# A change to a kernel

A Trainium2 kernel in raw Bass. Each change is traced through the code before it is run; then its result is given, and at the end why.

## The inputs

The reference program's inputs, by name, type and shape:

~~~text
x: float32 [6250, 32]
src: int32 [200000]
dst: int32 [200000]
edge_attr_3: float32 [200000, 3]
edge_weight1: float32 [200000, 1]
L0_gnn_stn1_w: float32 [125, 1, 64]
L0_gnn_stn1_b: float32 [64]
L0_gnn_stn2_w: float32 [125, 64, 64]
L0_gnn_stn2_b: float32 [64]
L0_gnn_stn3_w: float32 [64, 64]
L0_gnn_stn3_b: float32 [64]
L0_gnn_stn4_w: float32 [64, 3]
L0_gnn_stn4_b: float32 [3]
L0_gnn_conv_w: float32 [125, 32, 32]
L0_gnn_conv_b: float32 [32]
L1_gnn_W1: float32 [96, 32]
L1_gnn_b1: float32 [32]
L1_gnn_W2: float32 [32, 32]
L1_gnn_b2: float32 [32]
L1_gnn_W3: float32 [32, 32]
L1_gnn_b3: float32 [32]
L1_gnn_W4: float32 [32, 32]
L1_gnn_b4: float32 [32]
~~~

## The kernel

This version passes the check below. Parts that the changes do not touch are left out, as marked.

~~~python
from contextlib import ExitStack
import numpy as np
import concourse.bass as bass
from concourse import mybir
F32 = mybir.dt.float32
F16 = mybir.dt.float16
BF16 = mybir.dt.bfloat16
I32 = mybir.dt.int32
U32 = mybir.dt.uint32
ALU = mybir.AluOpType
ACT = mybir.ActivationFunctionType
AX = mybir.AxisListType.X
PE, DVE, ACTE, POOL = (mybir.EngineType.PE, mybir.EngineType.DVE, mybir.EngineType.Activation,
                       mybir.EngineType.Pool)
ds = bass.ds
P = 128
# ... lines 17 to 26 left out
KS, K3 = 5, 125
CH = 16
# ... lines 29 to 47 left out
HB = NBLK // 2
# ... lines 49 to 52 left out
ROWS, COLS = HI + NA, 64 + ND1
# ... lines 54 to 65 left out
class Steps:
    def __init__(self, eng, sem, base=0, turns=None):
        self.eng, self.sem, self.base, self.n, self.turns = eng, sem, base, 0, turns
    def add(self, ins):
        ins.then_inc(self.sem, 1)
        self.n += 1
    def wait(self):
        self.eng.wait_ge(self.sem, self.base + self.n)
        if self.turns is not None:
            self.eng.sem_inc(self.turns, 1)
    def do(self, ins):
        self.add(ins)
        self.wait()
# ... lines 79 to 106 left out
        def sb(name, shape, dt=F32, ctx=root):
            return ctx.enter_context(nc.sbuf_tensor(name, shape, dt))
# ... lines 109 to 118 left out
        g.sb, g.sem = sb, sem
        g.spare = sb("spare", [1, 2 * DEEP])
        def open_sent(pool, sent, at=0):
# ... lines 122 to 144 left out
        g.before = sb("before", [P, P], F16)
# ... lines 146 to 179 left out
            g.edges = sb("edges", [P, NT, EDGE_W], F32, c)
# ... lines 181 to 185 left out
def sort_edges(g, c, x, src, dst, attr, wt):
    nc, sem = g.nc, g.sem
    sb = lambda n, s, d=F32: g.sb(n, s, d, c)
# ... lines 189 to 199 left out
    HALF = STEP // 2
# ... lines 201 to 210 left out
        for q, (bank, at) in enumerate(cells):
# ... lines 212 to 229 left out
    with nc.Block() as block:
# ... lines 231 to 283 left out
        def _(dve):
# ... lines 285 to 303 left out
            st.wait()
            st.do(dve.scalar_tensor_tensor(row_no[:, :], of_b[:, :], -float(HI), g.nodecol[:, 0:1], ALU.mult, ALU.add))
            st.add(dve.tensor_scalar(pick_b[:, :], g.iotaf[:, 0:NA], row_b[:, :], None, ALU.is_equal))
            st.add(dve.tensor_scalar(shift_b[:, :], g.iotaf[0:NA, 0:P], float(HI), g.nodecol[0:NA, 0:1],
                                     ALU.subtract, ALU.is_equal))
# ... lines 309 to 366 left out
    with nc.Block() as block:
# ... lines 368 to 379 left out
        def _(dve):
# ... lines 381 to 396 left out
            st.add(dve.tensor_scalar(tiles_i[:, :], tiles[:, :], float(P - 1), None, ALU.add))
            st.add(dve.tensor_copy(node[:, :], node_i[:, :]))
            st.do(dve.tensor_scalar(group_i[:, :], degree[:, :], float(GSLOT - 1), None, ALU.add))
            st.add(dve.tensor_scalar(tiles_i[:, :], tiles_i[:, :], 7, None, ALU.logical_shift_right))
            st.add(dve.tensor_scalar(beyond[:, :], node[:, :], float(N), FAR, ALU.is_ge, ALU.mult))
            st.do(dve.tensor_scalar(group_i[:, :], group_i[:, :], 4, None, ALU.logical_shift_right))
            st.add(dve.tensor_copy(tiles[:, :], tiles_i[:, :]))
            st.add(dve.tensor_scalar(cum[:, :], node[:, :], float(N), None, ALU.is_lt))
# ... lines 405 to 410 left out
            st.do(dve.tensor_tensor(first[:, :], cum[:, :], groups[:, :], ALU.subtract))
# ... lines 412 to 415 left out
            st.add(dve.tensor_tensor(tiles[:, :], cum_b[:, :], tiles[:, :], ALU.subtract))
# ... lines 417 to 419 left out
            st.add(dve.tensor_scalar(start_b[:, 0, 64:64 + ND], tiles[:, :], float(P), None, ALU.mult))
            st.do(dve.scalar_tensor_tensor(start_all[:, 0, 0:64], first[:, :], float(GSLOT), beyond[:, :], ALU.mult, ALU.add))
# ... lines 422 to 438 left out
            st.add(dve.tensor_scalar(count_b[:, :], count_b[:, :], float(NBUCK - 1), None, ALU.min))
            st.do(dve.tensor_scalar(count_a[:, :], count_a[:, :], float(NA - 1), None, ALU.min))
            st.do(dve.scalar_tensor_tensor(count_b[:, :], count_a[:, :], float(16 - ND), count_b[:, :],
# ... lines 442 to 524 left out
    with nc.Block() as block:
        @block.sync
        def _(sp):
            with sp.Fori(0, STEPS // 2) as i:
                for half in range(2):
                    k = i * 2 + half
                    sp.wait_ge(s_row_free, k + 1)
                    for kind in range(2):
                        sp.dma_start(rows[:, half, kind, :],
                                     g.hi_rows[kind:kind + 1, ds(k * STEP, STEP), :].rearrange("o t e -> o (t e)")
                                     .to_broadcast([P, STEP * P])).then_inc(s_row[half], 16)
                    for kind, first, n in ((0, 0, HI), (1, HI, NA)):
                        sp.dma_start(rows_both[first:first + n, half, :],
                                     g.hi_rows[kind:kind + 1, ds(k * STEP, STEP), :].rearrange("o t e -> o (t e)")
# ... lines 539 to 543 left out
        def _(dve):
            dve.sem_inc(s_row_free, 2)
            def alike(out, of, column, k):
                return dve.tensor_tensor(out, of.rearrange("p (t e) -> p t e", t=STEP),
                                         column[:, ds(k * STEP, STEP)].unsqueeze(2).to_broadcast([P, STEP, P]),
# ... lines 549 to 551 left out
            def hots(k, half, filled):
# ... lines 553 to 560 left out
                st.wait()
# ... lines 562 to 565 left out
            def places(i, r):
# ... lines 567 to 574 left out
                st.wait()
# ... lines 576 to 583 left out
                st.add(dve.scalar_tensor_tensor(idx[:, r, :], low_i[:, 0:STEP], float(NTS), high_i[:, 0:STEP],
                                                ALU.mult, ALU.add))
                st.do(dve.scalar_tensor_tensor(idx_b[:, ds(k * STEP, STEP)], low_i[:, STEP:2 * STEP], float(NT),
# ... lines 587 to 597 left out
        def _(act):
            def step(i, r, follows):
# ... lines 600 to 602 left out
                for first, n, kept in ((0, 64, of_s), (64, ND1, of_b)):
                    last = act.activation(by_tile(table[0:ROWS, half, :, :])[:, :, :, first:first + n],
                                          by_tile(acc[0:ROWS, :, 0:HALF * COLS])[:, :, :, first:first + n], ACT.Copy,
                                          scale=kept[0:ROWS, :])
                last.then_inc(s_table, 1)
                act.wait_ge(s_sent[r], i * (STEP * 16) + 16)
                act.activation(stage[:, r, :, :], row_of[:, ds(k * STEP, STEP), :], ACT.Copy).then_inc(s_stage, 1)
            all_steps(act, step)
        @block.tensor
        def _(pe):
# ... lines 613 to 615 left out
            def step(i, r, follows):
# ... lines 617 to 622 left out
                for q, (bank, at) in enumerate(cells):
# ... lines 624 to 647 left out
def group_tables(g, c, ptr):
    nc, sem = g.nc, g.sem
    sb = lambda n, s, d=F32: g.sb(n, s, d, c)
# ... lines 651 to 661 left out
    with nc.Block() as block:
        @block.sync
        def _(sp):
            for b, (c0, n) in enumerate(blocks):
                sp.dma_start(by_chunk[0:n, b, :],
                             g.group_node[c0 * P:(c0 + n) * P, :].rearrange("(c j) o -> c (j o)", j=P)).then_inc(s_in, 16)
            with nc.allow_non_contiguous_dma(reason="one value for a node"):
                sp.dma_start(g.rdeg[:, :], g.degrees.rearrange("(b p) o -> p (b o)", p=P)).then_inc(s_in, 16)
        @block.vector
        def _(dve):
# ... lines 672 to 675 left out
            for b, (c0, n) in enumerate(blocks):
# ... lines 677 to 682 left out
            for b, (c0, n) in enumerate(blocks):
# ... lines 684 to 689 left out
            for b, (c0, n) in enumerate(blocks):
# ... lines 691 to 701 left out
            st.do(dve.scalar_tensor_tensor(g.node_in[:, :], ptr[:, 1, 0:NCK], -float(P), node[:, :], ALU.mult, ALU.add))
        @block.tensor
        def _(pe):
            pe.wait_ge(s_last, 1)
            for b, (c0, n) in enumerate(blocks):
# ... lines 707 to 710 left out
            for b, (c0, n) in enumerate(blocks):
# ... lines 712 to 715 left out
            for b, (c0, n) in enumerate(blocks):
# ... lines 717 to 720 left out
class HatBuffers:
    def __init__(self, knots, pos, ramp, hats, outer, mask):
        self.knots, self.pos, self.ramp = knots, pos, ramp
        self.hats, self.outer, self.mask = hats, outer, mask
def hat_buffers(sb, tiles, sides):
    return HatBuffers(knots=sb("knots", [P, KS - 1]), pos=sb("pos", [P, tiles, 3]),
                      ramp=sb("ramp", [P, tiles * 3, KS + 1]),
                      hats=sb("hats", [P, tiles * 3, KS]), outer=sb("outer", [P, tiles, KS * KS]),
                      mask=sb("hat_mask", [P, tiles, sides, KS]))
def spline_hats(dve, st, v, tiles):
    ramp = v.ramp[:, :, :]
    shape = [P, tiles * 3, KS - 1]
    st.do(dve.scalar_tensor_tensor(ramp[:, :, 1:KS],
                                   v.pos[:, :, :].rearrange("p t d -> p (t d)").unsqueeze(2).to_broadcast(shape),
                                   float(KS - 1), v.knots[:, :].unsqueeze(1).to_broadcast(shape),
                                   ALU.mult, ALU.subtract))
    st.do(dve.tensor_scalar(ramp[:, :, 1:KS - 1], ramp[:, :, 1:KS - 1], 1.0, None, ALU.min))
    st.do(dve.tensor_scalar(ramp[:, :, 2:KS], ramp[:, :, 2:KS], 0.0, None, ALU.max))
    st.do(dve.tensor_tensor(v.hats[:, :, :], ramp[:, :, 0:KS], ramp[:, :, 1:KS + 1], ALU.subtract))
    hat = v.hats[:, :, :].rearrange("p (t d) k -> p t d k", d=3)
    st.add(dve.tensor_tensor(v.outer[:, :, :].rearrange("p t (a b) -> p t a b", a=KS),
                             hat[:, :, 0, :].unsqueeze(3).to_broadcast([P, tiles, KS, KS]),
                             hat[:, :, 1, :].unsqueeze(2).to_broadcast([P, tiles, KS, KS]), ALU.mult))
    return hat[:, :, 2, :]
def set_hats(dve, st, v):
    st.add(dve.memset(v.ramp[:, :, 0:1], 1.0))
    st.add(dve.memset(v.ramp[:, :, KS:KS + 1], 0.0))
    for n in range(KS - 1):
        st.add(dve.memset(v.knots[:, n:n + 1], float(n)))
    st.wait()
class Sending:
    def __init__(self, g, c, tag):
        sb = lambda n, s, d=F32: g.sb(f"{tag}_{n}", s, d, c)
# ... lines 754 to 757 left out
def bring_edges(g, sp, v, turns):
    rows = g.edge_rows.rearrange("(p t) w -> p t w", p=P)
    idx = g.edge_idx.rearrange("(p t) -> p t", p=P)
    with sp.Fori(0, turns) as i:
        for r in range(DEEP):
            k = i * DEEP + r
            sp.wait_ge(v.s_sent[r], i * (STEP * 16) + 16)
            sp.dma_start(v.rows[:, r, :, :], rows[:, ds(k * STEP, STEP), :]).then_inc(v.s_in[r], 16)
            sp.dma_start(v.idx[:, r, :], idx[:, ds(k * STEP, STEP)]).then_inc(v.s_in[r], 16)
# ... lines 767 to 778 left out
def add_nodes(dve, g, part, total, k, width):
    (block,) = load_values(g.nc, DVE, g.base[0:1, ds(k, 1)], NBLK - 2)
    at = total[:, :, :].rearrange("p b f -> p (b f)")[:, ds(block * width, 2 * width)]
    return dve.tensor_tensor(at, at, part, ALU.add)
def first_conv(g, c, stn1_w, stn1_b):
    nc, sem = g.nc, g.sem
    sb = lambda n, s, d=F32: g.sb(n, s, d, c)
# ... lines 786 to 790 left out
    offsets, away = sbl("knot_offsets", [P, 5]), sbl("middle_knot_distance", [P, 2, CH, 3])
    sides = sbl("hat_sides", [P, 2, 2, CH * 3, 2])
    hats, outer, mask = sbl("hats", [P, 2, CH * 3, KS]), sbl("outer", [P, CH, KS * KS]), sbl("hat_mask", [P, CH, KS])
# ... lines 794 to 798 left out
    s_edges, s_w, s_dve, s_set = sem("s_edges"), sem("s_w1"), sem("s_dve_d"), sem("s_set_d")
    s_away, s_hats = sem("s_middle_knot_distance"), sem("s_hats")
    s_basis, s_sum, s_out, s_hot, s_node, s_added = (sem(n) for n in (
        "s_basis", "s_group_sums", "s_group_sums_out", "s_node_hot", "s_node_sums", "s_nodes_added"))
# ... lines 803 to 805 left out
        for half in range(2):
# ... lines 807 to 810 left out
        for half in range(2):
            chunk(LOOP - 1, half, False, True)
    with ExitStack() as c_ps:
        pa = c_ps.enter_context(nc.psum_tensor("pa1", [P, 2, 512], F32))
        pn = c_ps.enter_context(nc.psum_tensor("pn1", [P, 2, 512], F32))
        with nc.Block() as block:
            @block.sync
            def _(sp):
                sp.dma_start(g.edges[:, 0:NTS, :], g.slots.rearrange("(p t) w -> p t w", p=P)).then_inc(s_edges, 16)
                sp.wait_ge(s_set, 1)
# ... lines 821 to 828 left out
            def _(dve):
# ... lines 830 to 832 left out
                st.add(dve.memset(g.edges[:, NTS:, :], 0.0))
                st.add(dve.memset(basis[:, :, :, K3:KB], 0.0))
                st.do(dve.memset(members[:, :, :], 0.0))
                st.do(dve.tensor_scalar(low[:, 0:GT], g.iotaf[:, 0:GT], float(GSLOT), g.nodecol[:, 0:1],
                                        ALU.mult, ALU.subtract))
                st.do(dve.tensor_scalar(low[:, GT:2 * GT], low[:, 0:GT], 0.0, None, ALU.is_le))
                st.do(dve.tensor_scalar(low[:, 2 * GT:3 * GT], low[:, 0:GT], -float(GSLOT), None, ALU.is_gt))
# ... lines 840 to 842 left out
                for n, value in enumerate((1.0, -3.0, -2.0, 2.0, 4.0)):
                    st.add(dve.memset(offsets[:, n:n + 1], value))
                st.wait()
                dve.sem_inc(s_set, 1)
                dve.wait_ge(s_edges, 16)
                BASE, S = st.n, 3
                def make_basis(k, half):
                    st = Steps(dve, s_dve, k * S + BASE)
                    dve.wait_ge(s_hats, k + 1)
                    st.do(dve.tensor_tensor(hats[:, half, :, 1:KS:2], sides[:, half, 0, :, :], sides[:, half, 1, :, :],
                                            ALU.min))
                    hat = hats[:, half, :, :].rearrange("p (t d) k -> p t d k", d=3)
                    st.add(dve.tensor_tensor(outer[:, :, :].rearrange("p t (a b) -> p t a b", a=KS),
                                             hat[:, :, 0, :].unsqueeze(3).to_broadcast([P, CH, KS, KS]),
                                             hat[:, :, 1, :].unsqueeze(2).to_broadcast([P, CH, KS, KS]), ALU.mult))
                    st.do(dve.tensor_tensor(mask[:, :, :], hat[:, :, 2, :],
                                            g.edges[:, ds(k * CH, CH), 4].unsqueeze(2).to_broadcast([P, CH, KS]),
                                            ALU.mult))
                    dve.wait_ge(s_sum, k + 1)
                    dve.tensor_tensor(basis[:, half, :, 0:K3].rearrange("p t (a b) -> p t a b", b=KS),
                                      outer[:, :, :].unsqueeze(3).to_broadcast([P, CH, KS * KS, KS]),
                                      mask[:, :, :].unsqueeze(2).to_broadcast([P, CH, KS * KS, KS]),
                                      ALU.mult).then_inc(s_basis, 1)
                    dve.wait_ge(s_basis, k + 3)
                    assert st.n == S
                def node_hot(k, half):
                    dve.wait_ge(s_node, k + 1)
                    dve.tensor_scalar(hot[:, half, :], g.iotaf[:, 0:2 * P], g.node_in[:, ds(k, 1)], None,
                                      ALU.is_equal).then_inc(s_hot, 1)
                def add(k, half):
                    dve.wait_ge(s_node, k + 3)
                    dve.wait_ge(s_added, k + 1)
                    add_nodes(dve, g, pn[:, half, 0:2 * KB], total, k, KB).then_inc(s_added, 1)
# ... lines 876 to 889 left out
            def _(act):
                def make_hats(k, half):
                    act.wait_ge(s_basis, k + 1)
                    at = g.edges[:, ds(k * CH, CH), 0:3]
                    hat = hats[:, half, :, :].rearrange("p (t d) k -> p t d k", d=3)
                    side = sides[:, half, :, :, :].rearrange("p s (t d) n -> p s t d n", d=3)
                    slope = float(KS - 1)
                    act.activation(away[:, half, :, :], at, ACT.Abs, bias=offsets[:, 2:3], scale=slope).then_inc(s_away, 1)
                    act.activation(hat[:, :, :, 0], at, ACT.Relu, bias=offsets[:, 0:1], scale=-slope)
                    act.activation(hat[:, :, :, 4], at, ACT.Relu, bias=offsets[:, 1:2], scale=slope)
                    act.activation(side[:, 0, :, :, 0], at, ACT.Copy, scale=slope)
                    act.activation(side[:, 1, :, :, 0], at, ACT.Relu, bias=offsets[:, 3:4], scale=-slope)
                    act.activation(side[:, 0, :, :, 1], at, ACT.Relu, bias=offsets[:, 2:3], scale=slope)
                    act.activation(side[:, 1, :, :, 1], at, ACT.Identity, bias=offsets[:, 4:5], scale=-slope)
                    act.wait_ge(s_away, k + 1)
                    act.activation(hat[:, :, :, 2], away[:, half, :, :], ACT.Relu, bias=offsets[:, 0:1],
                                   scale=-1.0).then_inc(s_hats, 1)
                def chunk(i, half, first, last):
                    k = i * 2 + half
                    if not last:
                        make_hats(k + 2, half)
# ... lines 911 to 913 left out
                act.wait_ge(s_set, 1)
                act.wait_ge(s_edges, 16)
                for k in range(2):
                    make_hats(k, k)
                all_chunks(act, chunk)
            @block.tensor
            def _(pe):
# ... lines 921 to 924 left out
                pe.sem_inc(s_basis, 2)
                pe.wait_ge(s_set, 1)
                def group_sums(k, half):
                    pe.wait_ge(s_basis, k + 3)
# ... lines 929 to 961 left out
    with ExitStack() as c_ps:
# ... lines 963 to 965 left out
        with nc.Block() as block:
# ... lines 967 to 1003 left out
            def _(dve):
                st = Steps(dve, s_dve2)
                st.do(dve.tensor_copy(dst_i[:, :], g.edges[:, 0:NTS, 3]))
# ... lines 1007 to 1037 left out
def second_conv(g, c, w_dram):
    nc, sem = g.nc, g.sem
    sb = lambda n, s, d=F32: g.sb(f"c2_{n}", s, d, c)
    sm = lambda n: sem(f"s_c2_{n}")
    width = H
    KP = P // width
    HALF = CH // 2
# ... lines 1045 to 1048 left out
    v = hat_buffers(sb, HALF, 1)
# ... lines 1050 to 1055 left out
    outer = sb("products", [K3, 2, width, P])
# ... lines 1057 to 1059 left out
    s_w, s_set, s_dve = sm("w"), sm("set"), sm("dve")
    s_near = [[sm(f"near_sent{h}{r}") for r in range(ROUNDS)] for h in range(2)]
    s_kept_h, s_away = sm("near_h_kept"), [sm(f"near_h_out{h}") for h in range(2)]
    s_idx, s_tick, s_pe_turn = sm("idx"), sm("turns"), sm("pe_turns")
    s_basis, s_outer, s_kept, s_used = sm("basis"), sm("outer"), sm("outer_kept"), sm("outer_used")
    s_turned, s_fold, s_y = sm("out_turned"), sm("out_folded"), sm("y")
    s_hot, s_node, s_added = sm("node_hot"), sm("node_sums"), sm("nodes_added")
    pa = c.enter_context(nc.psum_tensor("c2_pa", [P, 4, 512], F32))
    py = c.enter_context(nc.psum_tensor("c2_py", [P, 512], F32))
    pf = c.enter_context(nc.psum_tensor("c2_pf", [P, 512], F32))
    pn = c.enter_context(nc.psum_tensor("c2_pn", [P, 512], F32))
    by_round = outer[:, :, :, :].rearrange("p h f (j r s) -> p h r j s f", r=4, s=2)
    def all_chunks(eng, chunk):
        for half in range(2):
# ... lines 1074 to 1077 left out
        for half in range(2):
            chunk(LOOP - 1, half, False, True)
    near_rows = g.near_h.rearrange("(p t) f -> p t f", p=P)
    with nc.Block() as block:
        @block.sync
        def _(sp):
            sp.wait_ge(s_set, 1)
            sp.dma_start(weights[:, :, :], w_dram).then_inc(s_w, 16)
            with sp.Fori(0, LOOP) as i:
                for half in range(2):
                    k = i * 2 + half
                    sp.wait_ge(s_kept_h, k + 1)
                    sp.dma_start(near_rows[:, ds(k * CH, CH), :], near_h[:, half, :, :]).then_inc(s_away[half], 16)
            for half in range(2):
                sp.wait_ge(s_away[half], LOOP * 16 + 16)
        @block.gpsimd
        def _(pool):
            def fetch(i, half):
                k = i * 2 + half
                pool.wait_ge(s_basis, k * 2 + 2)
# ... lines 1098 to 1108 left out
        def _(dve):
# ... lines 1110 to 1117 left out
            def take_index(k, half):
                dve.tensor_copy(idx[:, half, :], g.edges[:, ds(k * CH, CH), 3]).then_inc(s_idx, 1)
            set_hats(dve, st, v)
            dve.sem_inc(s_set, 1)
            dve.sem_inc(s_outer, 2 * ROUNDS)
            dve.sem_inc(s_basis, 4)
            for h in range(2):
                dve.sem_inc(s_away[h], 16)
                take_index(h, h)
            PART = 7
            BASE, S = st.n, 2 * PART
            def make_basis(k, half, loads, part):
                st = Steps(dve, s_dve, k * S + BASE + (S - PART if part else 0))
                at = g.edges[:, ds(k * CH + part * HALF, HALF), :]
                tiles = slice(part * HALF, (part + 1) * HALF)
                st.do(dve.tensor_copy(v.pos[:, :, :], at[:, :, 0:3]))
                hat_z = spline_hats(dve, st, v, HALF)
                st.do(dve.tensor_tensor(real[:, :, :], at[:, :, 4].unsqueeze(2).to_broadcast([P, HALF, 2]),
                                        side[:, :].unsqueeze(1).to_broadcast([P, HALF, 2]), ALU.mult))
                dve.wait_ge(s_outer, k * ROUNDS + (2 * part + 2 + ROUNDS))
                dve.tensor_tensor(basis[:, part, :, :].rearrange("p t (a b) -> p t a b", b=KS),
                                  v.outer[:, :, :].unsqueeze(3).to_broadcast([P, HALF, KS * KS, KS]),
                                  hat_z.unsqueeze(2).to_broadcast([P, HALF, KS * KS, KS]), ALU.mult)
                for r in (2 * part, 2 * part + 1):
                    dve.wait_ge(s_near[half][r], loads * (TR * 16))
                dve.wait_ge(s_away[half], loads * 16)
                kept = dve.tensor_copy(near_h[:, half, tiles, :], near[:, half, tiles, H:H + F])
                if part:
                    kept.then_inc(s_kept_h, 1)
                    take_index(k + 2, half)
                dve.tensor_tensor(apart[:, part, :, :, :],
                                  near[:, half, tiles, 0:width].unsqueeze(2).to_broadcast([P, HALF, 2, width]),
                                  real[:, :, :].unsqueeze(3).to_broadcast([P, HALF, 2, width]),
                                  ALU.mult).then_inc(s_basis, 1)
                dve.wait_ge(s_basis, k * 2 + (part + 5))
            def add(k):
                dve.wait_ge(s_node, k + 1)
                dve.wait_ge(s_added, k + 1)
                add_nodes(dve, g, pn[:, 0:2 * width], total, k, width).then_inc(s_added, 1)
            def chunk(i, half, first, last):
# ... lines 1158 to 1162 left out
                dve.tensor_scalar(hot[:, :], g.iotaf[:, 0:2 * P], g.node_in[:, ds(k, 1)], None,
# ... lines 1164 to 1166 left out
            for k in range(2):
                for part in range(2):
                    make_basis(k, k, 1, part)
# ... lines 1170 to 1200 left out
        def _(pe):
# ... lines 1202 to 1204 left out
            pe.wait_ge(s_set, 1)
            pe.wait_ge(s_w, 16)
            def outer_products(k, half, rnd, loads):
                if rnd % 2 == 0:
                    pe.wait_ge(s_basis, k * 2 + (rnd // 2 + 5))
# ... lines 1210 to 1218 left out
            def weigh(k, half, rnd):
# ... lines 1220 to 1222 left out
                for f in range(rnd * width // ROUNDS, (rnd + 1) * width // ROUNDS):
                    n = f % KP
                    last = pe.matmul(py[n * width:(n + 1) * width, 0:P], weights[:, f, :], outer[:, half, f, :],
# ... lines 1226 to 1255 left out
def shift_network(g, c, stn2_b, stn3_w, stn3_b, stn4_w, stn4_b):
    nc, sem = g.nc, g.sem
    sb = lambda n, s, d=F32: g.sb(n, s, d, c)
# ... lines 1259 to 1289 left out
    with ExitStack() as c1:
# ... lines 1291 to 1293 left out
        with nc.Block() as block:
            @block.sync
            def _(sp):
                with nc.allow_non_contiguous_dma(reason="a bias column"):
# ... lines 1298 to 1327 left out
            def _(act):
                act.wait_ge(s_w, 64)
                for n in range(NG):
                    act.wait_ge(s_tr, n + 1)
                    act.activation(hT[:, n * 512:(n + 1) * 512], pt[0:H, n % 2, :], ACT.Copy).then_inc(s_hT, 1)
                    if n:
                        act.wait_ge(s_d3, n)
                        act.activation(h3[:, (n - 1) * 512:n * 512], pd[0:H, (n - 1) % 2, :], ACT.Identity,
                                       bias=b3[:, :]).then_inc(s_h3, 1)
                act.wait_ge(s_d3, NG)
                act.activation(h3[:, (NG - 1) * 512:NG * 512], pd[0:H, (NG - 1) % 2, :], ACT.Identity,
                               bias=b3[:, :]).then_inc(s_h3, 1)
# ... lines 1340 to 1358 left out
def third_conv(g, c, w_dram):
    nc, sem = g.nc, g.sem
    sb = lambda n, s, d=F32: g.sb(f"c3_{n}", s, d, c)
    sm = lambda n: sem(f"s_c3_{n}")
    KP = P // F
    HALF = CH // 2
    ROUNDS, TR = 4, CH // 4
    LOOP = NCK // 2
# ... lines 1367 to 1373 stand in the diff
    near, bits = sb("near", [P, 2, CH, F]), sb("lane_bits", [P, 3], I32)
    sending = Sending(g, c, "c3")
    outer = sb("products", [K3, 2, F, P])
    fold = sb("fold", [P, F])
    turned, y = sb("group_out_turned", [P, P]), sb("group_out", [P, F])
    hot = sb("node_hot", [P, 2 * P])
    own_idx = sb("own_idx", [P, DEEP], U32)
    own, own_wide, own_pos = sb("own_shift", [P, 2, 4]), sb("own_wide", [P, CH, 3]), sb("own_pos", [P, CH, 3])
# ... lines 1382 to 1384 left out
    hot_hi, num_hi = sb("dst_hot_hi", [P, 2, CH, HB], F16), sb("dst_num_hi", [P, CH, HB], F16)
    chosen, moved = sb("t_chosen", [P, CH, HB, 3]), sb("t_of_dst", [P, CH, 3])
    s_w, s_set, s_dve = sm("w"), sm("set"), sm("dve")
    s_back, s_row, s_own = ([sm(f"{n}{h}") for h in range(2)] for n in ("near_in", "dst_rows", "own_shifts_sent"))
    s_own_idx = sm("own_idx")
    s_tick, s_pe_turn = sm("turns"), sm("pe_turns")
    s_basis, s_outer, s_kept, s_used = sm("basis"), sm("outer"), sm("outer_kept"), sm("outer_used")
    s_turned, s_fold, s_y = sm("out_turned"), sm("out_folded"), sm("y")
# ... lines 1393 to 1398 stand in the diff
    small = c.enter_context(nc.psum_tensor("c3_small", [P, 512], F32))
    pf, pn, ps = small[:, 0:F], small[:, F:3 * F], small[:, 3 * F:3 * F + CH * 3]
    by_round = outer[:, :, :, :].rearrange("p h f (j r s) -> p h r j s f", r=4, s=2)
    TAIL = 4
    def all_chunks(eng, chunk):
        for half in range(2):
            chunk(0, half, half == 0, NCK)
# ... lines 1406 to 1413 left out
    with nc.Block() as block:
        @block.sync
        def _(sp):
            sp.wait_ge(s_set, 1)
            sp.dma_start(weights[:, :, :], w_dram).then_inc(s_w, 16)
            def dst_rows(k, half):
                sp.dma_start(rows[:, half, :], g.dst_rows[ds(k * CH, CH), :].rearrange("t e -> (t e)").unsqueeze(0)
                             .to_broadcast([P, CH * P])).then_inc(s_row[half], 16)
            def four_chunks(i, last):
                for n in range(DEEP):
# ... lines 1424 to 1427 left out
                    sp.wait_ge(s_basis, k * 2 + 2)
                    sp.dma_start(near[:, n % 2, :, :], near_rows[:, ds(k * CH, CH), :]).then_inc(s_back[n % 2], 16)
                    sp.wait_ge(sending.s_sent[n], i * (STEP * 16) + 16)
                    step = i * DEEP + (EARLY + n)
                    sp.dma_start(sending.rows[:, n, :, :], edge_rows[:, ds(step * STEP, STEP), :]).then_inc(sending.s_in[n], 16)
                    sp.dma_start(sending.idx[:, n, :], edge_idx[:, ds(step * STEP, STEP)]).then_inc(sending.s_in[n], 16)
# ... lines 1434 to 1439 left out
        def _(pool):
            g.open_sent(pool, sending.s_sent)
            g.open_sent(pool, s_own, DEEP)
            with pool.Fori(0, NCK // DEEP) as i:
                for half in range(2):
                    pool.wait_ge(s_own[half], i * 32 + 16)
                pool.tensor_copy(own_idx[:, :], g.group_n[:, ds(i * DEEP, DEEP)]).then_inc(s_own_idx, 1)
# ... lines 1447 to 1464 left out
        def _(dve):
            st = Steps(dve, s_dve)
            st.add(dve.memset(total[:, :, :], 0.0))
            st.do(dve.tensor_copy(num_hi[:, :, :], g.iota16[:, 0:HB].unsqueeze(1).to_broadcast([P, CH, HB])))
            st.do(dve.tensor_scalar(bits[:, 0:1], g.nodecol_i[:, 0:1], 4, 1, ALU.logical_shift_right, ALU.bitwise_and))
            st.do(dve.tensor_copy(side[:, 1:2], bits[:, 0:1]))
            st.do(dve.tensor_scalar(side[:, 0:1], side[:, 1:2], -1.0, 1.0, ALU.mult, ALU.add))
# ... lines 1472 to 1478 stand in the diff
            st.do(dve.tensor_scalar(bits[:, 2:3], g.nodecol_i[:, 0:1], GT - 1, None, ALU.bitwise_and))
            st.do(dve.tensor_copy(part, bits[:, 2:3]))
# ... lines 1481 to 1494 stand in the diff
                for b in range(2):
                    dve.tensor_scalar(hot_lo[:, half, b, :], rows[:, half, :], g.nodecol[:, b:b + 1], None, ALU.is_equal)
                dve.tensor_tensor(hot_hi[:, half, :, :], num_hi[:, :, :],
                                  g.dst_hi[:, ds(k * CH, CH)].unsqueeze(2).to_broadcast([P, CH, HB]),
                                  ALU.is_equal).then_inc(s_dst, 1)
            def choose(k, half, rnd):
                dve.wait_ge(s_dst, k + 1)
                dve.wait_ge(s_got, k * ROUNDS + (rnd + 1 + 2 * ROUNDS))
                tiles = slice(rnd * TR, (rnd + 1) * TR)
                dve.tensor_tensor(chosen[:, tiles, :, :].rearrange("p j h d -> p (j h) d"),
# ... lines 1505 to 1517 stand in the diff
                dve.tensor_tensor(own_wide[:, :, :], own[:, half, 0:3].unsqueeze(1).to_broadcast([P, CH, 3]),
                                  in_tile[:, :].unsqueeze(2).to_broadcast([P, CH, 3]), ALU.mult).then_inc(s_wide, 1)
# ... lines 1520 to 1542 stand in the diff
                                  near[:, half, part * HALF:(part + 1) * HALF, :].unsqueeze(2)
                                  .to_broadcast([P, HALF, 2, F]),
                                  real[:, :, :].unsqueeze(3).to_broadcast([P, HALF, 2, F]),
                                  ALU.mult).then_inc(s_basis, 1)
                dve.wait_ge(s_basis, k * 2 + (part + 5))
            def add(k):
                dve.wait_ge(s_node, k + 1)
                dve.wait_ge(s_added, k + 1)
# ... lines 1551 to 1561 stand in the diff
                if not first:
# ... lines 1563 to 1596 stand in the diff
        def _(act):
            def keep(k, half, rnd):
                act.wait_ge(s_outer, k * ROUNDS + (rnd + 1 + 2 * ROUNDS))
                for r in range(4):
                    last = act.activation(by_round[:, half, r, rnd * TR:(rnd + 1) * TR],
# ... lines 1602 to 1607 stand in the diff
            def chunk(i, half, first, left):
                k = i * 2 + half
                if left >= 1:
                    act.wait_ge(s_used, k + 1)
                for rnd in range(ROUNDS):
                    if left >= 1:
# ... lines 1614 to 1621 stand in the diff
            keep_out(NCK - 1)
        @block.tensor
        def _(pe):
            pe.sem_inc(s_added, 1)
            pe.sem_inc(s_kept, 1)
            pe.sem_inc(s_used, 1)
            pe.sem_inc(s_spread, 1)
            pe.sem_inc(s_got, 2 * ROUNDS)
            pe.wait_ge(s_set, 1)
# ... lines 1631 to 1643 left out
            def spread(k):
                pe.wait_ge(s_wide, k + 3)
                pe.wait_ge(s_taken, k + 1)
                pe.matmul(ps, of_group[:, :], own_wide[:, :, :].rearrange("p t d -> p (t d)"),
                          start=True, stop=True).then_inc(s_spread, 1)
            def outer_products(k, half, rnd):
                if rnd % 2 == 0:
                    pe.wait_ge(s_basis, k * 2 + (rnd // 2 + 5))
# ... lines 1652 to 1662 left out
            def weigh(k, half, rnd):
# ... lines 1664 to 1666 left out
                for f in range(rnd * F // ROUNDS, (rnd + 1) * F // ROUNDS):
                    n = f % KP
                    last = pe.matmul(py[n * F:(n + 1) * F, 0:P], weights[:, f, :], outer[:, half, f, :],
# ... lines 1670 to 1672 left out
            def fold_out(k, taken):
                pe.wait_ge(s_turned, k + 1)
                pe.wait_ge(s_taken, taken)
# ... lines 1676 to 1685 left out
            def chunk(i, half, first, left):
                k = i * 2 + half
                for rnd in range(ROUNDS):
                    if left >= 1:
                        outer_products(k + 1, 1 - half, rnd)
                    if rnd == 0 and not first:
                        fold_out(k - 1, k + 4 if left >= 2 else NCK + 1)
                    if rnd == 1 and not first:
                        node_sums(k - 1)
                    weigh(k, half, rnd)
                    if left >= 3:
                        gather(k + 3, 1 - half, rnd)
                        if rnd == 2:
                            spread(k + 3)
# ... lines 1700 to 1710 stand in the diff
def end_first_layer(g, c, conv_b):
    nc, sem = g.nc, g.sem
    sb = lambda n, s, d=F32: g.sb(n, s, d, c)
    bv = sb("conv_bv", [P, F])
    ln = NormBuffers(mean=g.mean, var=g.var, std=g.std, sq=sb("ln_sq2", [P, NBLK, F]))
    s_b, s_dve, s_var, s_std = sem("s_conv_b"), sem("s_dve_l"), sem("s_var2"), sem("s_std2")
    with nc.Block() as block:
        @block.sync
# ... lines 1719 to 1737 left out
def bucket_rows(g, c):
# ... lines 1739 to 1744 left out
    with nc.Block() as block:
        @block.sync
        def _(sp):
            sp.dma_start(g.table_b[0:1, :], g.tab_b.rearrange("(o n) -> o n", o=1)).then_inc(s_table, 16)
            sp.dma_start(g.edges[:, :, :], g.edges_b.rearrange("(p t) w -> p t w", p=P)).then_inc(s_edges, 16)
# ... lines 1750 to 1769 left out
        def _(pe):
            pe.wait_ge(s_edges, 16)
            for m in range(2 * NQ):
# ... lines 1773 to 1776 left out
                pe.transpose(ptr[0:n, m % 2, 0:P], g.edges[:, q * P:q * P + n, kind], g.ident[:, :]).then_inc(s_tr, 1)
# ... lines 1778 to 1782 left out
def second_layer(g, c, W1, b1, W2, b2, W3, b3, W4, b4, out):
    nc, sem = g.nc, g.sem
    sb = lambda n, s, d=F32: g.sb(n, s, d, c)
# ... lines 1786 to 1791 left out
    with ExitStack() as c_ps:
# ... lines 1793 to 1819 left out
        with nc.Block() as block:
            @block.sync
            def _(sp):
                def bring_rows(k, half):
                    for kind in range(2):
                        sp.dma_start(rows[:, half, kind, :],
                                     g.local_rows[kind:kind + 1, ds(k * SH, SH), :].rearrange("o t e -> o (t e)")
                                     .to_broadcast([P, SH * P])).then_inc(s_row[half], 16)
                def bring_blocks(n, b):
                    both = load_values(nc, mybir.EngineType.SP, g.table_b[0:1, ds(n * G, G)], NA * 16 - 1)
                    for q in range(G):
                        d = nc.s_assert_within(both[q] & 15, min_val=0, max_val=ND - 1,
                                               skip_runtime_bounds_check_because="the table's blocks are clamped")
                        sp.dma_start(own_d[:, b, q, :],
                                     hparts[:, ds(d * (NJD * 3 * F), NJD * 3 * F)]).then_inc(s_own_d[b], 16)
# ... lines 1835 to 1853 left out
            def _(dve):
# ... lines 1855 to 1865 left out
                def two_chunks(i, more):
                    for half in range(2):
# ... lines 1868 to 1872 left out
                        for pair in range(NPAIR):
# ... lines 1874 to 1889 left out
                            for q in range(pair % 2 * 2, pair % 2 * 2 + 2):
                                t = k * SH + gr * G + q
                                dve.tensor_scalar(hot_e[:, gr % 2, q, 0:DST_SB], g.iota16[:, :],
                                                  g.edges[:, ds(t, 1), 1:2].rearrange("p a b -> p (a b)"), None, ALU.is_equal)
                                last = dve.tensor_scalar(hot_e[:, gr % 2, q, DST_SB:], g.iota16[:, 0:SRC_SB],
                                                         g.edges[:, ds(t, 1), 0:1].rearrange("p a b -> p (a b)"), None, ALU.is_equal)
# ... lines 1896 to 1903 left out
            def _(act):
                def take_blocks(n, b):
                    both = load_values(nc, ACTE, g.table_b[0:1, ds(n * G, G)], NA * 16 - 1)
                    for q in range(G):
                        a = both[q] >> 4
                        last = act.activation(own_s[:, b, q, :], hparts[:, ds(a * (NJS * 3 * F), NJS * 3 * F)], ACT.Copy)
                    last.then_inc(s_own, 1)
                def square(half, j):
                    act.activation(hot_s[:, half, j, :], rows[:, half, 0, :], ACT.Square,
                                   bias=minus[:, j:j + 1]).then_inc(s_square, 1)
                def equal(half, j, squares):
                    act.wait_ge(s_square, squares)
                    return act.activation(hot_s[:, half, j, :], hot_s[:, half, j, :], ACT.Relu, bias=g.onecol[:, :],
                                          scale=-1.0)
# ... lines 1918 to 1943 left out
            def _(pool):
                with pool.Fori(0, LOOP) as i:
                    for half in range(2):
                        for gr in range(NG_CH):
# ... lines 1948 to 1952 left out
                            pool.tensor_tensor(prod[:, b, :, :], got[:, b, :, :],
                                               g.edges[:, ds(i * (2 * SH) + (half * SH + gr * G), G), 2].unsqueeze(2)
# ... lines 1955 to 1957 left out
                            pool.tensor_tensor(rest[:, b, :, :], prod[:, b, :, :], upper(prod)[:, b, :, :],
                                               ALU.subtract).then_inc(s_rest, 1)
                            pool.wait_ge(s_rest, n + 1)
                            pool.sem_inc(s_tick, 1)
                            pool.tensor_tensor(low[:, b, :, :], rest[:, b, :, :], upper(rest)[:, b, :, :],
                                               ALU.subtract).then_inc(s_low, 1)
            @block.tensor
            def _(pe):
# ... lines 1966 to 1988 left out
                def add_up(i, m, both):
# ... lines 1990 to 1994 left out
                    for p in range(2):
                        a, d = both[pair % 4 * 2 + p] >> 4, both[pair % 4 * 2 + p] & 15
                        q = pair % 2 * 2 + p
                        for side, nj, sb0, col, hot0 in ((0, NJD, d, MI, 0), (1, NJS, a, MO, DST_SB)):
                            for j in range(nj):
                                for part in (upper(prod), upper(rest), low):
                                    last = pe.matmul(
                                        acc[:, ds(sb0 * (nj * F) + (j * F + col), F)],
                                        hot_e[:, b, q, hot0 + j * P:hot0 + (j + 1) * P],
                                        part[:, b, q, side * F:(side + 1) * F],
# ... lines 2005 to 2007 left out
                def two_chunks(i, more):
                    for m in range(2 * NPAIR):
                        if m + AHEAD < 2 * NPAIR or more:
                            gather(i, m + AHEAD)
                        if m % 4 == 0:
                            both = load_values(nc, PE, g.table_b[0:1, ds(i * (2 * SH) + 2 * m, 8)], NA * 16 - 1)
# ... lines 2014 to 2032 left out
    ws = [sb(f"mlp_w{n}", [k, F]) for n, (_, _, k) in enumerate(layers)]
# ... lines 2034 to 2043 left out
    with nc.Block() as block:
        @block.sync
        def _(sp):
            for n, (w, b, k) in enumerate(layers):
                sp.dma_start(ws[n][:, :], w).then_inc(s_w, 16)
                with nc.allow_non_contiguous_dma(reason="a bias column"):
# ... lines 2050 to 2082 left out
        def _(act):
            act.wait_ge(s_w, 128)
            for n in range(NG):
                for layer in range(4):
# ... lines 2087 to 2089 left out
                    act.activation(act_t[:, layer, n % 2, :], pd[0:F, layer, :], ACT.Tanh,
                                   bias=bs[layer][:, :]).then_inc(s_act[layer], 1)
# ... lines 2092 to 2128 left out
~~~

## The check

Each version is built for the chip and then run in the instruction-level simulator with its race detector on. The run must end, and the outputs must be finite and agree with the reference within bounds. A version can fail by a data race, a semaphore race, a deadlock, NaN or inf, wrong values, a read of memory that it has not written, or a refusal by the build. The simulator fills memory that was never written with NaN and refuses most reads of bytes that still belong to an earlier tile.

## Change 1, to the kernel above

~~~diff
--- before.py
+++ after.py
@@ -1367,7 +1367,9 @@
     REP = P // (2 * F)
     total = g.acc
     weights = sb("weights", [K3, F, F])
-    v = hat_buffers(sb, HALF, 1)
+    pos, away = sb("pos", [P, 2, CH, 3]), sb("knot_distance", [P, 2, CH * 3, KS - 2])
+    offsets, hats = sb("knot_offsets", [P, KS]), sb("hats", [P, 2, CH * 3, KS])
+    xy = sb("outer", [P, HALF, KS * KS])
     basis = sb("basis", [P, 2, HALF, K3])
     apart = sb("near_apart", [P, 2, HALF, 2, F])
     side, real = sb("side", [P, 2]), sb("real", [P, HALF, 2])
@@ -1393,6 +1395,7 @@
     s_hot, s_node, s_added = sm("node_hot"), sm("node_sums"), sm("nodes_added")
     s_wide, s_spread, s_taken = sm("own_wide"), sm("own_spread"), sm("own_taken")
     s_dst, s_got, s_chosen, s_sum, s_moved = (sm(n) for n in ("dst_hots", "t_gathered", "t_chosen", "t_summed", "moved"))
+    s_pos, s_away, s_hats = sm("pos"), sm("knot_distance"), sm("hats")
     pa = c.enter_context(nc.psum_tensor("c3_pa", [P, 4, 512], F32))
     py = c.enter_context(nc.psum_tensor("c3_py", [P, 512], F32))
     pt = c.enter_context(nc.psum_tensor("c3_pt", [P, 2, 512], F32))
@@ -1472,7 +1475,7 @@
             st.do(dve.tensor_tensor(fold[:, :], g.ident[:, 0:F], g.ident[:, F:2 * F], ALU.add))
             for n in range(2, KP):
                 st.do(dve.tensor_tensor(fold[:, :], fold[:, :], g.ident[:, n * F:(n + 1) * F], ALU.add))
-            part = v.outer[:, 1, 0:1]
+            part = xy[:, 1, 0:1]
             st.do(dve.tensor_scalar(bits[:, 1:2], g.nodecol_i[:, 0:1], 3, None, ALU.logical_shift_right))
             st.do(dve.tensor_copy(part, bits[:, 1:2]))
             st.do(dve.tensor_scalar(in_tile[:, :], g.iotaf[:, 0:CH], part, None, ALU.is_equal))
@@ -1481,14 +1484,17 @@
             st.do(dve.tensor_scalar(of_group[:, :].rearrange("p (n s) -> p n s", s=GSLOT),
                                     g.iotaf[:, 0:GT].unsqueeze(2).to_broadcast([P, GT, GSLOT]), part, None,
                                     ALU.is_equal))
-            set_hats(dve, st, v)
+            for n, value in enumerate((1.0, -1.0, -2.0, -3.0)):
+                st.add(dve.memset(offsets[:, n:n + 1], value))
+            st.wait()
             dve.sem_inc(s_set, 1)
             dve.sem_inc(s_outer, 2 * ROUNDS)
             dve.sem_inc(s_basis, 4)
             dve.sem_inc(s_wide, 2)
             dve.sem_inc(s_taken, 1)
+            dve.sem_inc(s_hats, 2)
             dve.sem_inc(s_chosen, 2)
-            BASE, PART = st.n, 8
+            BASE, PART = st.n, 2
             def dst_hots(k, half, filled):
                 dve.wait_ge(s_row[half], filled * 16)
                 dve.wait_ge(s_got, k * ROUNDS + 4)
@@ -1505,13 +1511,19 @@
                                   pt[:, rnd % 2, 0:TR * HB * 3].rearrange("p (n d) -> p n d", d=3),
                                   hot_hi[:, half, tiles, :].rearrange("p j h -> p (j h)").unsqueeze(2)
                                   .to_broadcast([P, TR * HB, 3]), ALU.mult).then_inc(s_chosen, 1)
-            def move(k):
+            def move(k, half):
                 dve.wait_ge(s_chosen, k * ROUNDS + (ROUNDS + 2))
                 dve.tensor_reduce(moved[:, :, :], chosen[:, :, :, :].rearrange("p t h d -> p t d h"), AX,
                                   ALU.add).then_inc(s_sum, 1)
                 dve.wait_ge(s_sum, k + 1)
-                at = g.edges[:, ds(k * CH, CH), 0:3]
-                dve.tensor_tensor(at, at, moved[:, :, :], ALU.add).then_inc(s_moved, 1)
+                dve.wait_ge(s_hats, k + 1)
+                dve.tensor_tensor(pos[:, half, :, :], g.edges[:, ds(k * CH, CH), 0:3], moved[:, :, :],
+                                  ALU.add).then_inc(s_moved, 1)
+                dve.wait_ge(s_moved, k * 2 + 1)
+                dve.wait_ge(s_taken, k + 2)
+                dve.tensor_tensor(pos[:, half, :, :], pos[:, half, :, :], own_pos[:, :, :], ALU.subtract).then_inc(s_moved, 1)
+                dve.wait_ge(s_moved, k * 2 + 2)
+                dve.tensor_scalar(pos[:, half, :, :], pos[:, half, :, :], 0.0, 1.0, ALU.max, ALU.min).then_inc(s_pos, 1)
             def own_shifts(k, half, loads):
                 dve.wait_ge(s_own[half], loads * 16 + 16)
                 dve.wait_ge(s_spread, k + 1)
@@ -1520,23 +1532,21 @@
             def take_own(k):
                 dve.wait_ge(s_spread, k + 2)
                 dve.tensor_copy(own_pos[:, :, :], ps.rearrange("p (t d) -> p t d", d=3)).then_inc(s_taken, 1)
-            def make_hats(k, part):
+            def make_outer(k, half, part):
                 st = Steps(dve, s_dve, k * (2 * PART) + (BASE + part * PART))
-                if part == 0:
-                    dve.wait_ge(s_taken, k + 2)
-                    dve.wait_ge(s_moved, k + 1)
+                dve.wait_ge(s_hats, k + 3)
                 at = g.edges[:, ds(k * CH + part * HALF, HALF), :]
-                st.do(dve.tensor_tensor(v.pos[:, :, :], at[:, :, 0:3], own_pos[:, part * HALF:(part + 1) * HALF, :],
-                                        ALU.subtract))
-                st.do(dve.tensor_scalar(v.pos[:, :, :], v.pos[:, :, :], 0.0, 1.0, ALU.max, ALU.min))
-                spline_hats(dve, st, v, HALF)
+                hat = hats[:, half, :, :].rearrange("p (t d) k -> p t d k", d=3)[:, part * HALF:(part + 1) * HALF, :, :]
+                st.add(dve.tensor_tensor(xy[:, :, :].rearrange("p t (a b) -> p t a b", a=KS),
+                                         hat[:, :, 0, :].unsqueeze(3).to_broadcast([P, HALF, KS, KS]),
+                                         hat[:, :, 1, :].unsqueeze(2).to_broadcast([P, HALF, KS, KS]), ALU.mult))
                 st.do(dve.tensor_tensor(real[:, :, :], at[:, :, 4].unsqueeze(2).to_broadcast([P, HALF, 2]),
                                         side[:, :].unsqueeze(1).to_broadcast([P, HALF, 2]), ALU.mult))
             def make_basis(k, half, loads, part):
-                hat_z = v.hats[:, :, :].rearrange("p (t d) k -> p t d k", d=3)[:, :, 2, :]
+                hat_z = hats[:, half, :, :].rearrange("p (t d) k -> p t d k", d=3)[:, part * HALF:(part + 1) * HALF, 2, :]
                 dve.wait_ge(s_outer, k * ROUNDS + (2 * part + 2 + ROUNDS))
                 dve.tensor_tensor(basis[:, part, :, :].rearrange("p t (a b) -> p t a b", b=KS),
-                                  v.outer[:, :, :].unsqueeze(3).to_broadcast([P, HALF, KS * KS, KS]),
+                                  xy[:, :, :].unsqueeze(3).to_broadcast([P, HALF, KS * KS, KS]),
                                   hat_z.unsqueeze(2).to_broadcast([P, HALF, KS * KS, KS]), ALU.mult)
                 dve.wait_ge(s_back[half], loads * 16)
                 dve.tensor_tensor(apart[:, part, :, :, :],
@@ -1551,11 +1561,12 @@
                 add_nodes(dve, g, pn, total, k, F).then_inc(s_added, 1)
             def chunk(i, half, first, left):
                 k = i * 2 + half
-                if left >= 2:
-                    make_hats(k + 2, 0)
                 if left >= 3:
                     choose(k + 3, 1 - half, 0)
+                if left >= 4:
+                    dst_hots(k + 4, half, i + 3)
                 if left >= 2:
+                    make_outer(k + 2, half, 0)
                     make_basis(k + 2, half, i + 2, 0)
                 if left >= 3:
                     choose(k + 3, 1 - half, 1)
@@ -1563,34 +1574,30 @@
                     add(k - 1)
                 dve.tensor_scalar(hot[:, :], g.iotaf[:, 0:2 * P], g.node_in[:, ds(k, 1)], None,
                                   ALU.is_equal).then_inc(s_hot, 1)
-                if left >= 2:
-                    make_hats(k + 2, 1)
                 if left >= 3:
                     own_shifts(k + 3, 1 - half, i + 2 + half)
+                if left >= 2:
+                    make_outer(k + 2, half, 1)
+                if left >= 3:
                     choose(k + 3, 1 - half, 2)
-                if left >= 4:
-                    dst_hots(k + 4, half, i + 3)
-                if left >= 3:
                     take_own(k + 3)
                 if left >= 2:
                     make_basis(k + 2, half, i + 2, 1)
                 if left >= 3:
                     choose(k + 3, 1 - half, 3)
-                    move(k + 3)
+                    move(k + 3, 1 - half)
             dst_hots(0, 0, 1)
             for k in range(3):
                 dst_hots(k + 1, (k + 1) % 2, (k + 1) // 2 + 1)
                 for rnd in range(ROUNDS):
                     choose(k, k % 2, rnd)
-                move(k)
-            own_shifts(0, 0, 1)
-            take_own(0)
+                own_shifts(k, k % 2, k // 2 + 1)
+                take_own(k)
+                move(k, k % 2)
             for k in range(2):
                 for part in range(2):
-                    make_hats(k, part)
+                    make_outer(k, k, part)
                     make_basis(k, k, 1, part)
-                own_shifts(k + 1, 1 - k, k + 1)
-                take_own(k + 1)
             all_chunks(dve, chunk)
             add(NCK - 1)
         @block.scalar
@@ -1602,6 +1609,19 @@
                                           pa[0:K3, r, 0:TR * P].rearrange("p (j e s f) -> p e j s f", e=REP, s=2, f=F)[:, 0],
                                           ACT.Copy)
                 last.then_inc(s_kept, 1)
+            def make_hats(k, half):
+                act.wait_ge(s_pos, k + 1)
+                act.wait_ge(s_basis, k * 2 + 2)
+                at = pos[:, half, :, :].rearrange("p t d -> p (t d)")
+                slope = float(KS - 1)
+                for n in range(1, KS - 1):
+                    last = act.activation(away[:, half, :, n - 1], at, ACT.Abs, bias=offsets[:, n:n + 1], scale=slope)
+                last.then_inc(s_away, 1)
+                act.activation(hats[:, half, :, 0], at, ACT.Relu, bias=offsets[:, 0:1], scale=-slope)
+                act.activation(hats[:, half, :, KS - 1], at, ACT.Relu, bias=offsets[:, KS - 2:KS - 1], scale=slope)
+                act.wait_ge(s_away, k + 1)
+                act.activation(hats[:, half, :, 1:KS - 1], away[:, half, :, :], ACT.Relu, bias=offsets[:, 0:1],
+                               scale=-1.0).then_inc(s_hats, 1)
             def keep_out(k):
                 act.wait_ge(s_fold, k + 1)
                 act.activation(y[:, :], pf, ACT.Copy).then_inc(s_y, 1)
@@ -1614,8 +1634,13 @@
                         keep(k + 1, 1 - half, rnd)
                     if rnd == 0 and not first:
                         keep_out(k - 1)
+                    if rnd == 0 and left >= 2:
+                        make_hats(k + 2, half)
                 act.wait_ge(s_used, k + 2)
                 act.activation(turned[:, :], py[:, 0:P], ACT.Copy).then_inc(s_turned, 1)
+            act.wait_ge(s_set, 1)
+            for k in range(2):
+                make_hats(k, k)
             for rnd in range(ROUNDS):
                 keep(0, 0, rnd)
             all_chunks(act, chunk)
@@ -1700,11 +1725,9 @@
             for k in range(3):
                 for rnd in range(ROUNDS):
                     gather(k, k % 2, rnd)
-            spread(0)
+                spread(k)
             for rnd in range(ROUNDS):
                 outer_products(0, 0, rnd)
-            for k in range(1, 3):
-                spread(k)
             all_chunks(pe, chunk)
             fold_out(NCK - 1, NCK + 1)
             node_sums(NCK - 1)
~~~

### Trace

**Step 1. The hunks in order.**
- Buffers: `v` (knots, pos, ramp, hats, outer, mask) goes. `pos [P,2,CH,3]`, `away [P,2,CH*3,3]`, `offsets [P,5]`, `hats [P,2,CH*3,5]` and `xy [P,HALF,25]` come.
- Semaphores `s_pos`, `s_away`, `s_hats` are added.
- Set-up: `part` lives in `xy`; four memsets of `offsets` replace `set_hats`; `s_hats` is primed by 2; `PART` goes from 8 to 2.
- `move` writes `pos[:, half]` instead of `g.edges`, subtracts `own_pos` and clamps. `s_moved` rises twice a chunk.
- DVE `make_hats` becomes `make_outer`; `make_basis` reads `hats` and `xy`.
- DVE chunk order: `dst_hots(k+4)` moves forward, `make_outer` takes the place of `make_hats`.
- DVE prologue: `own_shifts`, `take_own` and `move` run for k = 0, 1, 2 before any basis.
- ACT gets `make_hats`, called twice in the prologue and at round 0 of a chunk.
- PE prologue: `spread(k)` follows `gather(k, ...)`.

**Step 2. Shapes, operands, space.** `away[:, half, :, n - 1]` is [P,48], as is `at`. `hats[..., 1:4]` and `away` are both [P,48,3]. The sliced `hat[:, :, 0, :]` is [P,8,5], broadcast to [P,8,5,5]. All are SBUF fp32, legal for ACT and DVE. Old floats: 4+24+144+120+200+40 = 532. New: 96+288+5+480+200 = 1069. Growth is 2148 bytes a partition; the total cannot be formed from the printed lines.

**Step 3. Are the hats the same function, and is every read byte written?** `offsets` holds 1, -1, -2, -3 in columns 0 to 3; column 4 is unwritten. Reads take columns 0, n = 1..3, and `KS - 2` = 3, so column 4 is never read. Hat 0 is relu(1-4x), hat 4 is relu(4x-3), the middle ones relu(1-|4x-n|). For x clamped to [0,1] these are the five hats the ramp difference made. All five columns of `hats` are written before `s_hats`. The Trainium skill's "ScalarE: Activation LUTs" says that relu and abs are filler in every table set and gives them a budget of 1 ULP, so precision raises no question.

**Step 4. `s_hats` counts.** Primed 2; `make_hats(k)` brings k+3. `make_outer(k)` waits for `k + 3`: its own hats. `move(k)` waits for `k + 1`, so `make_hats(k-2)` has finished reading `pos[half]`. For k=0, 1 the primer meets it; for k=2 it needs 3, thus `make_hats(0)`. Can ACT's increment mix with the primer? ACT first waits `s_pos >= 1`, raised in `move(0)`, after `dve.sem_inc(s_hats, 2)`. The order is fixed.

**Step 5. Reuse of `hats` and `away`.** `make_hats(k)` waits `s_basis >= 2k+2`. Primed 4, two per chunk, this value means both parts of k-2: 4+2(k-1). The counted instruction is the `apart` multiply, issued after the read of `hats`; the Trainium skill's PSUM page calls the VectorE queue strict FIFO, and `basis` itself is handed to PE through this same increment. `away[half]` is rewritten only after `s_pos >= k+1`, behind `move(k)`, behind `s_hats >= k+1`, which is the last read of `away` for k-2. The read after write inside ACT is held by `act.wait_ge(s_away, k + 1)`.

**Step 6. Inside `move`.** `s_moved` goes 2k+1, then 2k+2, each waited before the next in-place operation. The clamp raises `s_pos`; only ACT reads next. `own_pos` is ready: `take_own(k)` makes `s_taken` 1+(k+1) = k+2, the value waited. The next `take_own` comes after the wait of 2k+2, so overwriting `own_pos` is ordered. `moved` is rewritten one chunk later, past those same waits.

**Step 7. `make_outer` steps.** Base is BASE+4k+2·part, and two increments follow (`st.add`, `st.do`), so one chunk uses 4 = 2·PART. `xy` and `real` are overwritten only after `dve.wait_ge(s_basis, k * 2 + (part + 5))`. The set-up use of `xy` as `part` ends with a `st.do`.

**Step 8. Prologue, by hand.**
- k=0: `dst_hots(1)` needs `s_got >= 8`, primed. `choose(0, r)` follows `gather(0, r)`. `own_shifts(0)` needs `s_spread >= 1`, primed, and gives `s_wide` 3. PE `spread(0)` waits 3 and `s_taken >= 1`, gives `s_spread` 2; `take_own(0)` waits 2. `move(0)` needs `s_chosen >= 6` = 2+4. `s_pos` is 1.
- k=1: `dst_hots(2)` needs 12, gathers of 0. `spread(1)` needs `s_wide` 4, `s_taken` 2.
- k=2: `own_shifts(2, 0, 2)` needs `s_own[0] >= 48`. `move(2)` needs hats 0; ACT is there, with `s_basis` 4 >= 2.
- Basis 0 and 1: `s_outer` waits 6, 8, 10, 12. 10 and 12 need `outer_products(0, ...)`, which PE reaches after `spread(2)`.

**Step 9. Does the third own load arrive before basis 0?** Previously `own_shifts(2)` came after basis 1. SP at k=2 stops at `s_basis >= 6`, which now comes only later, and the sending rows of slot 2 follow that wait. If Pool sent slot 2 before fetching own shift 2, this would close a cycle. Pool's order stands in lines 1447 to 1464, left out. The printed part copies four indices at once and awaits only `s_own`; nothing printed puts send 2 ahead of fetch 2. This stays a risk, not a finding.

**Step 10. Steady chunk k.** DVE: `choose(k+3, 0)` needs PE's `gather(k+3, 0)`, behind `fold_out(k-1, k+4)`, whose `s_taken` k+4 comes from `take_own(k+2)` in chunk k-1. `dst_hots(k+4)` needs `s_got >= 4k+20` = 8+4(k+3): gathers through k+2, already done. Its `hot_hi[half]` was last read by `choose(k+2, 3)`, closed by `move(k+2)`'s wait on `s_chosen`. ACT `make_hats(k+2)` needs `s_pos` k+3 and `s_basis` 2k+6, both from earlier chunks. It comes after `keep(k+1, ..., 0)` and `keep_out(k-1)`, neither needing DVE's `make_outer(k+2)`. `make_basis(k+2, 0)` needs `s_outer` 4k+14, PE round 1; part 1 needs 4k+16, round 3, past `spread(k+3)`, whose `own_shifts(k+3)` is issued earlier on DVE. No cycle. The row load of k+4 is issued in left-out SP lines.

**Step 11. The bank of `small`.** `spread(k+3)` waits for `s_wide` k+6, raised after `add(k-1)` has read `pn` in FIFO order. `fold_out(k)` with k+5 waits for `take_own(k+3)`. Bringing `own_shifts` closer to `add` removes hats steps, but not this order. In the prologue only `spread` and `take_own` touch the bank, alternating by `s_taken` and `s_spread`.

**Step 12. The tail.** left=3: no `dst_hots`, but `move(NCK-1)`. left=2: `make_hats(NCK-1)` and both `make_outer`. left=1, 0: neither. The guards on ACT and DVE are both `left >= 2`. `g.edges` no longer holds shifted positions; `bucket_rows` reloads it from `g.edges_b`, and the shown `make_outer` takes only column 4.

**Step 13. Weighing.** No fault stands on the printed lines. The riskiest new access is DVE overwriting `pos[:, half]` while ACT may read it, closed by `dve.wait_ge(s_hats, k + 1)`. The remaining doubt is a deadlock through Pool's unseen order for own shift 2, then space. The forecast is a pass.

Verdict before the run: it passes the check (chance of passing: 80 in 100).

### Result

The version passed the check. It also gave the right result on a Trainium2 chip.

## Why change 1 passed

A near version failed with a data race:

~~~text
RaceCondition: Single-core race (core 0)
WRITE(c3_pos) without proper synchronization with prior op READ(c3_pos) which is Activation instruction #4678, but this WRITE is only synchronized with Activation instructions through #4673.
Prior Instruction I-6522 : ACT Activation out=[dt.float32@c3_hats_set+4:[[480, 128], [5, 48]]] in=[dt.float32@c3_pos_set:[[96, 128], [1, 48]], dt.float32@c3_knot_offsets_set+3:[[5, 128], [1, 1]], 4, 0] func=ActivationFunctionType.Relu 
[cut]
~~~

From that version to this one:

~~~diff
--- before.py
+++ after.py
@@ -1493,4 +1493,5 @@
             dve.sem_inc(s_wide, 2)
             dve.sem_inc(s_taken, 1)
+            dve.sem_inc(s_hats, 2)
             dve.sem_inc(s_chosen, 2)
             BASE, PART = st.n, 2
@@ -1516,4 +1517,5 @@
                                   ALU.add).then_inc(s_sum, 1)
                 dve.wait_ge(s_sum, k + 1)
+                dve.wait_ge(s_hats, k + 1)
                 dve.tensor_tensor(pos[:, half, :, :], g.edges[:, ds(k * CH, CH), 0:3], moved[:, :, :],
                                   ALU.add).then_inc(s_moved, 1)
@@ -1533,5 +1535,5 @@
             def make_outer(k, half, part):
                 st = Steps(dve, s_dve, k * (2 * PART) + (BASE + part * PART))
-                dve.wait_ge(s_hats, k + 1)
+                dve.wait_ge(s_hats, k + 3)
                 at = g.edges[:, ds(k * CH + part * HALF, HALF), :]
                 hat = hats[:, half, :, :].rearrange("p (t d) k -> p t d k", d=3)[:, part * HALF:(part + 1) * HALF, :, :]
~~~

ACT now reads `pos[:, half]` in `make_hats`, while DVE's `move` rewrites the same half two chunks later. DVE's own order says nothing about ACT's reads. `move(k)` is kept right by `dve.wait_ge(s_hats, k + 1)`. With `dve.sem_inc(s_hats, 2)` in front, the count k+1 means that `make_hats(k - 2)` has made its last increment; the primer lets k = 0 and 1 through, and k = 2 needs 3, so `make_hats(0)`.

The near version has neither that wait nor the primer, and its `make_outer` waits for the unprimed `k + 1`. Its message names a write of `c3_pos` against Activation #4678. That instruction reads half 0 of `pos` with `c3_knot_offsets` at +3 and writes `c3_hats` at +4: the line for `hats[:, half, :, KS - 1]`. The write is synchronized only through #4673. The message does not print the writer; it is likely the `pos` write of `move(2)` over the reads of `make_hats(0)`.

The rule comes from the message and from the architecture page of the Trainium skill: engines run in parallel and are synchronized only through semaphores.

The trace in hindsight. The forecast was right. Step 4 decided it: `s_hats` at k+1 stands for `make_hats(k-2)`, and step 13 names that wait as the line on which the new `pos` access rests. The near version's race confirms the choice. Steps 9 and 10 rested partly on left-out lines: Pool's order for own shift 2, and the row load for k+4. The pass settles for the simulator that neither deadlocks and that the added 2148 bytes fit; the chip result also speaks for these. Step 11 did not follow ACT's read of `pf` in the shared bank; the `fold_out` and `node_sums` lines are partly left out.

To carry over. When work that reads a two-half buffer moves to another engine, check that the writer waits, before rewriting a half, for the count that covers the reader's last read two chunks back, and recount every wait on that semaphore once it is primed.
